# Reordering of the first-stage layer-norm statistics, the activation quantisation and the down-projection scale across the Pool, Vector and Scalar streams

A Trainium2 kernel in raw Bass, reviewed for correctness before it was run.

## The reference

~~~python
import numpy as np
import jax
import jax.numpy as jnp
def _softmax(x, axis=-1):
    return jax.nn.softmax(x, axis=axis)
def _gelu(x):
    return jax.nn.gelu(x, approximate=True)
def _silu(x):
    return jax.nn.silu(x)
def _sigmoid(x):
    return jax.nn.sigmoid(x)
def _layernorm(x, axis=-1, eps=1e-05):
    m = jnp.mean(x, axis=axis, keepdims=True)
    v = jnp.var(x, axis=axis, keepdims=True)
    return (x - m) / jnp.sqrt(v + eps)
def _scatter_add(tgt, idx, src, axis=0):
    return tgt.at[idx].add(src)
def _segment_sum(src, seg, n):
    return jax.ops.segment_sum(src, seg, n)
kernel_name = 'mk_flamingo_gated_d2_seqx_r8_effa5f'
def setup_inputs(seed: int=0):
    np.random.seed(seed)
    _w = jnp.asarray
    def _rec_inputs():
        import jax
        import jax.numpy as jnp
        _rk = jax.random.key(seed)
        x = -0.000125 + 0.9999 * jax.random.normal(jax.random.fold_in(_rk, 1), (8, 128, 256), jnp.float32)
        _lenS = 128 - jax.random.randint(jax.random.fold_in(_rk, 7), (8,), 0, max(1, 128 // 4) + 1, jnp.int32)
        _lenS2 = 128 - jax.random.randint(jax.random.fold_in(_rk, 8), (8,), 0, max(1, 128 // 4) + 1, jnp.int32)
        _ctx_2048P = jax.random.normal(jax.random.fold_in(_rk, 11), (8, 16, 256), jnp.float32)
        _ctx_2048c = jax.random.dirichlet(jax.random.fold_in(_rk, 511), 0.3 * jnp.ones((16,), jnp.float32), (8, 128))
        _ctx_2048t = jnp.einsum('bsk,bkd->bsd', _ctx_2048c, _ctx_2048P)
        _ctx_2048t = _ctx_2048t * jax.lax.rsqrt(jnp.mean(jnp.square(_ctx_2048t)) + 1e-12) * 0.953939
        ctx_2048 = -0.000514642 + 1.00011 * (_ctx_2048t + 0.3 * jax.random.normal(jax.random.fold_in(_rk, 611), (8, 128, 256), jnp.float32))
        _validS = jnp.arange(128)[None, :] < _lenS[:, None]
        _validS2 = jnp.arange(128)[None, :] < _lenS2[:, None]
        _causal = jnp.tril(jnp.ones((128, 128), dtype=bool))
        mask_BxS2_bk0 = jnp.logical_not(jnp.broadcast_to(_validS2[:, :], (8, 128)))
        mask_BxS2_ik0 = jnp.where(jnp.broadcast_to(_validS2[:, :], (8, 128)), 0, 1).astype(jnp.int32)
        _g = jax.random.normal(jax.random.fold_in(_rk, 9001), (2, 2), jnp.float32)
        _g = jnp.sign(_g) * jnp.maximum(jnp.abs(_g), 1.0) + (_g == 0) * 1.0
        g_xattn = _g[0]
        g_ffn = _g[1]
        return (x, ctx_2048, mask_BxS2_bk0, mask_BxS2_ik0, g_xattn, g_ffn)
    x, ctx_2048, mask_BxS2_bk0, mask_BxS2_ik0, g_xattn, g_ffn = _rec_inputs()
    def _L0_xattn_setup():
        import jax, jax.numpy as jnp
        import numpy as np
        key = jax.random.key(seed)
        k1, k2, k3 = jax.random.split(key, 3)
        B, S, D, M = (8, 256, 256, 128)
        hidden_states = jax.random.normal(k1, (B, S, D), dtype=jnp.float32)
        memory_tokens = jax.random.normal(k2, (B, M, D), dtype=jnp.float32)
        memory_mask = jax.random.randint(k3, (B, M), 0, 2).astype(jnp.bool_)
        return {'hidden_states': hidden_states, 'memory_tokens': memory_tokens, 'memory_mask': memory_mask}
    _L0_xattn_all = _L0_xattn_setup()
    _L0_xattn_in = {k: v for k, v in _L0_xattn_all.items() if k in ()}
    del _L0_xattn_all
    def _L0_ffn_setup():
        import jax, jax.numpy as jnp
        import numpy as np
        D_MODEL = 256
        D_FF = 1024
        GSIZE = 64
        ACT_BITS = 8
        QB = 2 ** (ACT_BITS - 1) - 1
        EPS = 1e-05
        def _ste(x, q):
            return x + jax.lax.stop_gradient(q - x)
        def _quant_weight_1b(w):
            scale = jnp.mean(jnp.abs(w))
            return _ste(w, jnp.sign(w) * scale)
        def _quant_act(x):
            shp = x.shape
            xg = x.reshape(shp[:-1] + (shp[-1] // GSIZE, GSIZE))
            s = jnp.clip(jnp.max(jnp.abs(xg), axis=-1, keepdims=True), EPS, None)
            q = jnp.round(jnp.clip(xg * (QB / s), -QB, QB)) * (s / QB)
            return _ste(x, q.reshape(shp))
        def _bitlinear(x, w):
            return _quant_act(x) @ _quant_weight_1b(w).T
        key = jax.random.key(seed)
        kx, k1, k2, k3 = jax.random.split(key, 4)
        x = jax.random.normal(kx, (4, 256, D_MODEL), dtype=jnp.float32)
        w1 = jax.random.normal(k1, (D_FF, D_MODEL), dtype=jnp.float32) * 0.02
        w2 = jax.random.normal(k2, (D_FF, D_MODEL), dtype=jnp.float32) * 0.02
        w3 = jax.random.normal(k3, (D_MODEL, D_FF), dtype=jnp.float32) * 0.02
        return {'x': x, 'w1': w1, 'w2': w2, 'w3': w3}
    _L0_ffn_all = _L0_ffn_setup()
    _L0_ffn_in = {k: v for k, v in _L0_ffn_all.items() if k in ('w1', 'w2', 'w3')}
    del _L0_ffn_all
    def _L1_xattn_setup():
        import jax, jax.numpy as jnp
        import numpy as np
        import math
        H = 256
        NH = 16
        HD = H // NH
        EPS_LN = 1e-05
        RES_SCALE_MAX = 0.3
        def _nan_clean(x, lim=10000.0):
            return jnp.nan_to_num(x, nan=0.0, posinf=lim, neginf=-lim)
        key = jax.random.key(seed)
        ks = jax.random.split(key, 12)
        B, S, T = (4, 256, 32)
        std = 1.0 / math.sqrt(H)
        return {'hidden_states': jax.random.normal(ks[0], (B, S, H), jnp.float32), 'audio_tokens': jax.random.normal(ks[1], (B, T, H), jnp.float32), 'attention_mask': jax.random.randint(ks[2], (B, T), 0, 2, jnp.int32), 'Wq': jax.random.normal(ks[3], (H, H), jnp.float32) * std, 'bq': jnp.zeros((H,), jnp.float32), 'Wk': jax.random.normal(ks[4], (H, H), jnp.float32) * std, 'bk': jnp.zeros((H,), jnp.float32), 'Wv': jax.random.normal(ks[5], (H, H), jnp.float32) * std, 'bv': jnp.zeros((H,), jnp.float32), 'Wo': jax.random.normal(ks[6], (H, H), jnp.float32) * std, 'bo': jnp.zeros((H,), jnp.float32), 'ln_gamma': jnp.ones((H,), jnp.float32), 'ln_beta': jnp.zeros((H,), jnp.float32), 'residual_scale': jnp.float32(0.05)}
    _L1_xattn_all = _L1_xattn_setup()
    _L1_xattn_in = {k: v for k, v in _L1_xattn_all.items() if k in ('Wq', 'bq', 'Wk', 'bk', 'Wv', 'bv', 'Wo', 'bo', 'ln_gamma', 'ln_beta', 'residual_scale')}
    del _L1_xattn_all
    def _L1_ffn_setup():
        import jax, jax.numpy as jnp
        import numpy as np
        DIM_IN = 256
        DIM_HIDDEN = 1024
        key = jax.random.key(seed)
        k_x, k_g, k_u, k_d = jax.random.split(key, 4)
        s_in = 1.0 / np.sqrt(DIM_IN)
        s_hid = 1.0 / np.sqrt(DIM_HIDDEN)
        x = jax.random.normal(k_x, (4, 256, DIM_IN), dtype=jnp.float32)
        w_gate = jax.random.uniform(k_g, (DIM_HIDDEN, DIM_IN), jnp.float32, -s_in, s_in)
        w_up = jax.random.uniform(k_u, (DIM_HIDDEN, DIM_IN), jnp.float32, -s_in, s_in)
        w_down = jax.random.uniform(k_d, (DIM_IN, DIM_HIDDEN), jnp.float32, -s_hid, s_hid)
        return {'x': x, 'w_gate': w_gate, 'w_up': w_up, 'w_down': w_down}
    _L1_ffn_all = _L1_ffn_setup()
    _L1_ffn_in = {k: v for k, v in _L1_ffn_all.items() if k in ('w_gate', 'w_up', 'w_down')}
    del _L1_ffn_all
    return {'x': x, 'ctx_2048': ctx_2048, 'mask_BxS2_bk0': mask_BxS2_bk0, 'mask_BxS2_ik0': mask_BxS2_ik0, 'g_xattn': g_xattn, 'g_ffn': g_ffn, 'L0_ffn_w1': _L0_ffn_in['w1'], 'L0_ffn_w2': _L0_ffn_in['w2'], 'L0_ffn_w3': _L0_ffn_in['w3'], 'L1_xattn_Wq': _L1_xattn_in['Wq'], 'L1_xattn_bq': _L1_xattn_in['bq'], 'L1_xattn_Wk': _L1_xattn_in['Wk'], 'L1_xattn_bk': _L1_xattn_in['bk'], 'L1_xattn_Wv': _L1_xattn_in['Wv'], 'L1_xattn_bv': _L1_xattn_in['bv'], 'L1_xattn_Wo': _L1_xattn_in['Wo'], 'L1_xattn_bo': _L1_xattn_in['bo'], 'L1_xattn_ln_gamma': _L1_xattn_in['ln_gamma'], 'L1_xattn_ln_beta': _L1_xattn_in['ln_beta'], 'L1_xattn_residual_scale': _L1_xattn_in['residual_scale'], 'L1_ffn_w_gate': _L1_ffn_in['w_gate'], 'L1_ffn_w_up': _L1_ffn_in['w_up'], 'L1_ffn_w_down': _L1_ffn_in['w_down']}
def reference(x, ctx_2048, mask_BxS2_bk0, mask_BxS2_ik0, g_xattn, g_ffn, L0_ffn_w1, L0_ffn_w2, L0_ffn_w3, L1_xattn_Wq, L1_xattn_bq, L1_xattn_Wk, L1_xattn_bk, L1_xattn_Wv, L1_xattn_bv, L1_xattn_Wo, L1_xattn_bo, L1_xattn_ln_gamma, L1_xattn_ln_beta, L1_xattn_residual_scale, L1_ffn_w_gate, L1_ffn_w_up, L1_ffn_w_down):
    import jax
    import jax.numpy as jnp
    def _L0_xattn_ref(hidden_states, memory_tokens, memory_mask):
        import jax, jax.numpy as jnp
        import numpy as np
        B, S, D = hidden_states.shape
        scale = 1.0 / jnp.sqrt(jnp.asarray(D, hidden_states.dtype))
        scores = jnp.einsum('bsd,bmd->bsm', hidden_states, memory_tokens) * scale
        neg_inf = jnp.asarray(-1e+30, scores.dtype)
        scores = jnp.where(memory_mask[:, None, :], scores, neg_inf)
        attn = jax.nn.softmax(scores, axis=-1)
        readout = jnp.einsum('bsm,bmd->bsd', attn, memory_tokens)
        valid_b = jnp.any(memory_mask, axis=-1)
        out = jnp.where(valid_b[:, None, None], readout, jnp.zeros_like(readout))
        return out
    def _L0_ffn_ref(x, w1, w2, w3):
        import jax, jax.numpy as jnp
        import numpy as np
        D_MODEL = 256
        D_FF = 1024
        GSIZE = 64
        ACT_BITS = 8
        QB = 2 ** (ACT_BITS - 1) - 1
        EPS = 1e-05
        def _ste(x, q):
            return x + jax.lax.stop_gradient(q - x)
        def _quant_weight_1b(w):
            scale = jnp.mean(jnp.abs(w))
            return _ste(w, jnp.sign(w) * scale)
        def _quant_act(x):
            shp = x.shape
            xg = x.reshape(shp[:-1] + (shp[-1] // GSIZE, GSIZE))
            s = jnp.clip(jnp.max(jnp.abs(xg), axis=-1, keepdims=True), EPS, None)
            q = jnp.round(jnp.clip(xg * (QB / s), -QB, QB)) * (s / QB)
            return _ste(x, q.reshape(shp))
        def _bitlinear(x, w):
            return _quant_act(x) @ _quant_weight_1b(w).T
        h = jax.nn.silu(_bitlinear(x, w1)) * _bitlinear(x, w2)
        return _bitlinear(h, w3)
    def _L1_xattn_ref(hidden_states, audio_tokens, attention_mask, Wq, bq, Wk, bk, Wv, bv, Wo, bo, ln_gamma, ln_beta, residual_scale):
        import jax, jax.numpy as jnp
        import numpy as np
        import math
        H = 256
        NH = 16
        HD = H // NH
        EPS_LN = 1e-05
        RES_SCALE_MAX = 0.3
        def _nan_clean(x, lim=10000.0):
            return jnp.nan_to_num(x, nan=0.0, posinf=lim, neginf=-lim)
        B, S, _ = hidden_states.shape
        T = audio_tokens.shape[1]
        hs = _nan_clean(hidden_states).astype(jnp.float32)
        at = _nan_clean(audio_tokens).astype(jnp.float32)
        def proj(x, W, b, L):
            y = x @ W.T + b
            return y.reshape(B, L, NH, HD).transpose(0, 2, 1, 3)
        q = _nan_clean(proj(hs, Wq, bq, S))
        k = _nan_clean(proj(at, Wk, bk, T))
        v = _nan_clean(proj(at, Wv, bv, T))
        scale = max(math.sqrt(HD), 1e-08)
        scores = jnp.einsum('bhsd,bhtd->bhst', q, k) / scale
        scores = jnp.clip(scores, -50.0, 50.0)
        scores = jnp.nan_to_num(scores, nan=0.0, posinf=50.0, neginf=-50.0)
        attend = (attention_mask.astype(jnp.float32) > 0.5)[:, None, None, :]
        scores = jnp.where(attend, scores, -10000.0)
        scores = jnp.clip(scores, -50.0, 50.0)
        probs = jax.nn.softmax(scores, axis=-1)
        probs = jnp.nan_to_num(probs, nan=0.0, posinf=1.0, neginf=0.0)
        probs = probs / (probs.sum(axis=-1, keepdims=True) + 1e-08)
        ctx = jnp.einsum('bhst,bhtd->bhsd', probs, v)
        ctx = ctx.transpose(0, 2, 1, 3).reshape(B, S, H)
        delta = _nan_clean(ctx @ Wo.T + bo)
        rs = jnp.clip(residual_scale, 0.0, RES_SCALE_MAX)
        delta = rs * delta
        mu = delta.mean(axis=-1, keepdims=True)
        var = jnp.mean((delta - mu) ** 2, axis=-1, keepdims=True)
        delta = (delta - mu) / jnp.sqrt(var + EPS_LN) * ln_gamma + ln_beta
        return delta
    def _L1_ffn_ref(x, w_gate, w_up, w_down):
        import jax, jax.numpy as jnp
        import numpy as np
        DIM_IN = 256
        DIM_HIDDEN = 1024
        gate = jnp.einsum('bsd,hd->bsh', x, w_gate)
        up = jnp.einsum('bsd,hd->bsh', x, w_up)
        gated = jax.nn.silu(gate) * up
        return jnp.einsum('bsh,dh->bsd', gated, w_down)
    x = x + jnp.tanh(g_xattn[0]) * _L0_xattn_ref(_layernorm(x, axis=-1), ctx_2048, mask_BxS2_bk0)
    x = x + jnp.tanh(g_ffn[0]) * _L0_ffn_ref(_layernorm(x, axis=-1), L0_ffn_w1, L0_ffn_w2, L0_ffn_w3)
    x = x + jnp.tanh(g_xattn[1]) * _L1_xattn_ref(_layernorm(x, axis=-1), ctx_2048, mask_BxS2_ik0, L1_xattn_Wq, L1_xattn_bq, L1_xattn_Wk, L1_xattn_bk, L1_xattn_Wv, L1_xattn_bv, L1_xattn_Wo, L1_xattn_bo, L1_xattn_ln_gamma, L1_xattn_ln_beta, L1_xattn_residual_scale)
    x = x + jnp.tanh(g_ffn[1]) * _L1_ffn_ref(_layernorm(x, axis=-1), L1_ffn_w_gate, L1_ffn_w_up, L1_ffn_w_down)
    return x
_drawn_inputs = setup_inputs
def setup_inputs(seed=0):
    import zlib
    import numpy as np
    out = dict(_drawn_inputs(seed))
    spreads = {'g_ffn': (-1.0, 0.6),
     'L1_xattn_bq': (0.0, 0.279),
     'L1_xattn_bk': (0.0, 0.8),
     'L1_xattn_bv': (0.0, 0.1),
     'L1_xattn_bo': (0.0, 0.1),
     'L1_xattn_ln_gamma': (1.0, 0.2),
     'L1_xattn_ln_beta': (0.0, 0.1)}
    factors = {'L0_ffn_w1': 5.587, 'L0_ffn_w2': 5.087, 'L0_ffn_w3': 5.126}
    for name, (base, spread) in spreads.items():
        noise = np.random.default_rng([zlib.crc32(name.encode()), seed]).standard_normal(out[name].shape)
        drawn = base * np.exp(spread * noise) if base else spread * noise
        out[name] = jnp.asarray(drawn.astype(out[name].dtype))
    for name, factor in factors.items():
        out[name] = (out[name] * factor).astype(out[name].dtype)
    return out
~~~

## The kernel before

This version passed the check below.

Parts that the change does not touch are left out, as marked.

~~~python
import math
from contextlib import ExitStack
import concourse.bass as bass
from concourse import mybir
P = 128
NT = 8
D = 256
DC = D // P
FF = 1024
FC = FF // P
HALF = FF // 2
GS = 64
NH = 16
HD = D // NH
HB32 = 32
CT4 = P // HB32
HPC = P // HD
TG = 512
NG = NT * P // TG
TPG = TG // P
QB = 127.0
Q_EPS = 1e-5
LN_EPS = 1e-5
NEG = 1e30
MAGIC = 1.5 * 2.0 ** 23
CLIP = 50.0
EXP_HI = math.exp(CLIP)
EXP_LO = math.exp(-CLIP)
RES_MAX = 0.3
WARMUPS = 14
KV_PARTS = (("k", 0), ("v", 0), ("k", 1), ("k", 2), ("v", 1), ("k", 3), ("v", 2), ("v", 3))
KV_AT = (1, 2, 2, 3, 4, 5, 6, 7)
SIGN_ORDER = (0, 2, 4, 6, 1, 3, 5, 7)
SIGN_AT = {3: (0, 1, 2), 4: (3, 4), 5: (5, 6), 6: (7, 8), 7: (9, 10, 11)}
ABS_AT = {3: (0, 1), 4: (2, 3), 5: (4,), 6: (5, 6), 7: (7,)}
# ... lines 36 to 39 left out
ALU = mybir.AluOpType
ACT = mybir.ActivationFunctionType
AX = mybir.AxisListType
# ... lines 43 to 50 left out
def gated_block(nc, x, ctx, ctx_t, mask_b, mask_i, scalars, w0_in, w3_0, wqkvo, bq, bk, bv, bo,
                gamma, beta, w1_in, wd_1, ident_in, heads_in, out):
    with ExitStack() as stack:
        def sb(name, shape, dt=F32):
            return stack.enter_context(nc.sbuf_tensor(name, shape, dt))
        def sem(name):
            return stack.enter_context(nc.semaphore(name))
        X = sb("X", [P, NT, D])
        CTX = sb("CTX", [P, NT, D])
        CTXT = sb("CTXT", [P, DC, NT * P])
        MASK8 = sb("MASK8", [P, NT, P], U8)
        KTA = sb("KTA", [P, NT, DC, P])
        MASKI = sb("MASKI", [P, NT], I32)
        SC_HI = sb("SC_HI", [P, NT])
        GATES = sb("GATES", [P, 5])
        TANHG = sb("TANHG", [P, 4])
        VG = sb("VG", [P, NT])
        ident = sb("ident", [P, P])
        HM = sb("HM", [P, HPC])
        ONES = sb("ONES", [P, P])
        WARM = sb("WARM", [P, 1])
        MHALF = sb("MHALF", [P, 1])
        WRAW = sb("WRAW", [P, 3, DC * FF])
        SGN = sb("SGN", [P, 3, DC * FF], F32R)
        ABSP = sb("ABSP", [P, NT + 4])
        ABSS = sb("ABSS", [P, 3])
        WSC = sb("WSC", [P, 3])
        WHI = sb("WHI", [P, 3, DC * FF], F32R)
        WLO = sb("WLO", [P, 3, DC * FF], F32R)
        WQK = sb("WQK", [P, 4, DC, D])
        BQ = sb("BQ", [P, DC])
        BK = sb("BK", [P, DC])
        BV = sb("BV", [P, D])
        BO = sb("BO", [P, D])
        GAM = sb("GAM", [P, D])
        BET = sb("BET", [P, D])
        RES = sb("RES", [P, 1])
        ST = sb("ST", [P, 2, 6])
        STA = sb("STA", [P, NT, 6])
        MVS = sb("MVS", [P, NT, 2])
        RSTD = sb("RSTD", [P, NT])
# ... lines 92 to 97 left out
        XH = sb("XH", [P, 2, D])
        HT = sb("HT", [P, 2, DC, P])
        QM = sb("QM", [P, 2, DC, 2, P])
        AB = QM[:].rearrange("p b c e n -> p (b c e) n")
        SM = AB[:, 0:2, :]
        NMX = sb("NMX", [P, 2])
        EX = AB[:, 2:4, :]
        SUM = sb("SUM", [P, 2])
        RC = sb("RC", [P, 1])
        RR = sb("RR", [P, 1])
        ET = AB[:, 4:6, :]
        NMB = sb("NMB", [P, NT])
        NEG1 = sb("NEG1", [P, 1])
        C127 = sb("C127", [P, 1])
        XN = sb("XN", [P, 2, D // GS, GS + 1])
        XSD = sb("XSD", [P, 2, 4])
        XR = sb("XR", [P, 4])
        XRS = sb("XRS", [P, 4])
        XV = sb("XV", [P, D // GS + 1, GS + 1])
        XW = sb("XW", [P, D + GS])
        XQ = sb("XQ", [P, 2, D])
        XQH = sb("XQH", [P, 2, DC, P], F32R)
        XQL = sb("XQL", [P, 2, DC, P], F32R)
        SIL = sb("SIL", [P, 2, HALF])
        HBQ = sb("HBQ", [P, 4, FF])
        HB = sb("HB", [P, 2, FF // GS, GS + 1])
        MASKB = HBQ[:, 0, :].rearrange("p (t n) -> p t n", t=NT)
        HSD = sb("HSD", [P, 2, FF // GS])
        HR = sb("HR", [P, 2, FF // GS])
        HQ = HBQ[:, 2:4, :]
        HQH = sb("HQH", [P, FC, P], F32R)
        HQL = sb("HQL", [P, FC, P], F32R)
        V1 = sb("V1", [P, 2, NH, HB32])
        SEL = sb("SEL", [P, 2 * CT4, HB32])
        SPREAD = sb("SPREAD", [P, 2 * DC, P])
        VA = CTX
        PAR = sb("PAR", [P, 2])
        BQM = sb("BQM", [P, DC, 2])
        PR = HBQ[:].rearrange("p (b a) n -> p b (a n)", b=2)
        RD = sb("RD", [P, P // 2])
        C_OUT = HB[:].rearrange("p b g s -> p (b g s)")[:, 0:6 * D].rearrange("p (k n) -> p k n",
                                                                              k=6)
        OT, DL, XD, PV, D1, D2 = (C_OUT[:, k, :] for k in range(6))
        HTH = SGN[:, 0, :].rearrange("p (c n) -> p c n", c=DC)
        HTL = SGN[:, 1, :].rearrange("p (c n) -> p c n", c=DC)
        GUH = SGN[:, 2, 0:2 * TG].rearrange("p (b n) -> p b n", b=2)
        GUL = SGN[:, 2, 2 * TG:4 * TG].rearrange("p (b n) -> p b n", b=2)
        SG = SIL
        GU = QM[:].rearrange("p b c e n -> p b (c e n)")
        PB = [stack.enter_context(nc.psum_tensor(f"PB{i}", [P, 512], F32)) for i in range(8)]
# ... lines 148 to 166 left out
        def head_at(h):
            c, j, e = h // HPC, h % HPC // 2, h % 2
            return j * 4 * P + (2 * c + e) * P
        ld = {n: sem("ld_" + n) for n in ("x", "x2", "ctxt", "ctxt2", "ctx", "ctx2", "mask", "small",
                                          "ident", "w0", "w0b", "w3", "qk", "kv", "bk", "bias",
                                          "w1", "wd")}
        set_act, set_dve, set_pool = sem("set_act"), sem("set_dve"), sem("set_pool")
        set_pad = sem("set_pad")
        set_a = sem("set_a")
# ... lines 176 to 181 left out
        x_done = sem("x_done")
        ln_done = sem("ln_done")
        nm_x, xn_done = sem("nm_x"), sem("xn_done")
        xt_done = sem("xt_done")
# ... lines 186 to 246 left out
        def _(pool):
            nc.gpsimd.memset(MHALF[:], -0.5).then_inc(set_pool, 1)
            nc.gpsimd.memset(ONES[:], 1.0).then_inc(set_pool, 1)
            nc.gpsimd.memset(NEG1[:], -1.0).then_inc(set_pad, 1)
            nc.gpsimd.memset(C127[:], QB).then_inc(set_pad, 1)
            nc.gpsimd.memset(XN[:, :, :, GS:], Q_EPS).then_inc(set_pad, 1)
            nc.gpsimd.memset(HB[:, :, :, GS:], Q_EPS).then_inc(set_pad, 1)
            nc.gpsimd.memset(XV[:, D // GS:, :], 0.0).then_inc(set_pad, 1)
            nc.gpsimd.memset(V1[:], 0.0).then_inc(set_pool, 1)
            nc.gpsimd.memset(SEL[:], 0.0).then_inc(set_pool, 1)
            pool.wait_ge(set_pool, 4)
            for r in range(2 * CT4):
                nc.gpsimd.memset(SEL[:, r, r:r + 1], 1.0).then_inc(set_pool, 1)
            nc.gpsimd.memset(SEL[:, 0, 2 * CT4:], 1.0).then_inc(set_pool, 1)
            def rstd(t, m):
                pool.wait_ge(ve_ready, m + 3)
                nc.gpsimd.tensor_tensor(RSTD[:, bass.ds(t, 1)], MVS[:, bass.ds(t, 1), 1],
                                        MHALF[:], ALU.pow).then_inc(rstd_ready, 1)
            pool.wait_ge(set_pool, 1)
            for half in range(2):
                ts = slice(half * NT // 2, (half + 1) * NT // 2)
                pool.wait_ge(ve_ready, half + 1)
                nc.gpsimd.tensor_tensor(RSTD[:, ts], MVS[:, ts, 1],
                                        MHALF[:].broadcast_to([P, NT // 2]), ALU.pow
                                        ).then_inc(rstd_ready, 1)
            def norm_a(t, p):
                pool.wait_ge(xt_done, t - 1)
                pool.wait_ge(rstd_ready, 1 if t < NT // 2 else 2)
                nc.gpsimd.tensor_scalar(XH[:, p, :], X[:, t, :], MVS[:, t, 0:1],
                                        RSTD[:, t:t + 1], ALU.subtract, ALU.mult
                                        ).then_inc(ln_done, 1)
            def x_offset(t):
                nc.gpsimd.tensor_tensor(NMB[:, t:t + 1], MVS[:, t, 0:1], NEG1[:], ALU.mult
                                        ).then_inc(nm_x, 1)
                pool.wait_ge(nm_x, 2 * t + 1)
                pool.wait_ge(rstd_ready, t + 3)
                nc.gpsimd.tensor_tensor(NMB[:, t:t + 1], NMB[:, t:t + 1], RSTD[:, t:t + 1],
                                        ALU.mult).then_inc(nm_x, 1)
            def spread_rows(c, half):
                at = 4 * c + half
                rows = ident[:].rearrange("p (j s) -> p j s", s=HB32)[:, :, at:at + 3:2]
                nc.gpsimd.tensor_copy(
                    SPREAD[:, 2 * c + half, :].rearrange("p (j e d) -> p j e d", e=2, d=HD),
                    rows.unsqueeze(3).broadcast_to([P, CT4, 2, HD])).then_inc(set_spread, 1)
            x_groups = [P, D // GS, GS]
            def x_view(buf):
                return buf.rearrange("p (g s) -> p g s", s=GS)
            def x_factor(t):
                pool.wait_ge(b_xd, 5 * t + 2)
                nc.gpsimd.tensor_tensor(XRS[:], XR[:], C127[:].broadcast_to([P, D // GS]),
                                        ALU.mult).then_inc(b_xd, 1)
            def x_scale(t, p):
                x_factor(t)
                pool.wait_ge(b_xd, 5 * t + 3)
                nc.gpsimd.tensor_tensor(XV[:, 0:D // GS, 0:GS], XN[:, p, :, 0:GS],
                                        XRS[:].unsqueeze(2).broadcast_to(x_groups), ALU.mult
                                        ).then_inc(b_xd, 1)
            def x_quantised(t, p):
                pool.wait_ge(b_xd, 5 * t + 5)
                pool.wait_ge(xt_done, NT + t - 1)
                nc.gpsimd.tensor_tensor(x_view(XQ[:, p, :]), x_view(XW[:, 0:D]),
                                        XSD[:, p, :].unsqueeze(2).broadcast_to(x_groups),
                                        ALU.mult).then_inc(b_xq, 1)
            def step_a(t, p):
                if live(t + 2):
                    norm_a(t + 2, p)
                if live(t - 2):
                    rstd(t - 2, t - 2)
                    x_offset(t - 2)
                if t == 6:
                    x_scale(0, 0)
                if t == 7:
                    x_quantised(0, 0)
                    x_scale(1, 1)
            pool.wait_ge(set_pad, 5)
            for t in range(NT + 2):
                step_a(t, t % 2)
            x_quantised(1, 1)
            pool.wait_ge(ld["ident"], 16)
            for c in range(DC):
                for half in range(2):
                    spread_rows(c, half)
            def halves(buf, p, half):
                return buf[:, p, half * HALF:(half + 1) * HALF].rearrange("p (g s) -> p g s",
                                                                          s=GS)
            def spread(buf, p, half):
                g = HALF // GS
                return buf[:, p, half * g:(half + 1) * g].unsqueeze(2).broadcast_to([P, g, GS])
            def scale_h(t, p, half):
                pool.wait_ge(b_r, 2 * t + half + 1)
                h = h_part(p, half)
                nc.gpsimd.tensor_tensor(h, h, spread(HR, p, half), ALU.mult).then_inc(b_v, 1)
            def quantised_h(t, p, half):
                need(pool, b_ht, 2 * t - 3 + half)
                pool.wait_ge(b_w, 4 * t + 2 * half + 2)
                nc.gpsimd.tensor_tensor(halves(HQ, p, half), h_part(p, half),
                                        spread(HSD, p, half), ALU.mult).then_inc(b_hq, 1)
            def w_lo_slice(j):
                pool.wait_ge(w_hi, 2 * j + 2)
                for part in up_down(j):
                    nc.gpsimd.tensor_tensor(part(WLO), part(WRAW), part(WHI).bitcast(F32),
                                            ALU.subtract).then_inc(w_lo, 1)
            def step_b(t, p):
                if live(t - 1):
                    scale_h(t - 1, 1 - p, 1)
                if live(t + 2):
                    x_scale(t + 2, p)
                if live(t - 3):
                    rstd(t - 3, t - 3 + NT)
# ... lines 356 to 358 left out
                if live(t + 2):
                    x_quantised(t + 2, p)
                quantised_h(t, p, 0)
            pipeline(step_b, lag=0)
            def v_tile(t, p):
                for e in range(2):
                    need(pool, c_pv, t - 1)
                    nc.gpsimd.tensor_tensor(
                        V1[:, p, :, :].rearrange("p (g e) d -> p g e d", e=2)[
# ... lines 368 to 370 left out
                        BV[:].rearrange("p (g e d) -> p g e d", e=2, d=HD)[:, :, e, :],
                        ALU.add).then_inc(c_v, 1)
            def step_c(t, p):
                if live(t - 2):
                    pool.wait_ge(c_ve, t - 1)
                    nc.gpsimd.tensor_tensor(RSTD2[:], VE2[:], MHALF[:], ALU.pow
                                            ).then_inc(c_r2, 1)
                    pool.wait_ge(c_r2, t - 1)
                    nc.gpsimd.tensor_tensor(OFF2[:], NM2[:], RSTD2[:], ALU.mult
                                            ).then_inc(c_of, 1)
# ... lines 381 to 384 left out
                if live(t - 2):
                    pool.wait_ge(c_d1, t - 1)
                    nc.gpsimd.tensor_tensor(D2, D1, GAM[:], ALU.mult).then_inc(c_d2, 1)
                    pool.wait_ge(c_d2, t - 1)
                    pool.wait_ge(c_xb, t - 1)
                    nc.gpsimd.tensor_tensor(X[:, t - 2, :], X[:, t - 2, :], D2, ALU.add
                                            ).then_inc(x_done, 1)
                if live(t):
                    pool.wait_ge(ln_done, t + 1 + NT)
                    nc.gpsimd.tensor_tensor(X[:, t, :], X[:, t, :], BET[:], ALU.add
                                            ).then_inc(c_xb, 1)
            scale_h(NT - 1, 1, 1)
            rstd(NT - 3, 2 * NT - 3)
            quantised_h(NT - 1, 1, 1)
            pool.wait_ge(set_c, 1)
            pool.wait_ge(set_pool, 3)
            pool.wait_ge(c_vo, 4)
            v_tile(0, 0)
            rstd(NT - 2, 2 * NT - 2)
# ... lines 404 to 413 left out
        def _(dve):
# ... lines 415 to 420 left out
            def stats_eps(t, m):
                dve.wait_ge(mv_ready, m + 1)
                nc.vector.tensor_scalar(MVS[:, t, 1:2], MVS[:, t, 1:2], LN_EPS, None, ALU.add
                                        ).then_inc(ve_ready, 1)
            def stats(t, p, m):
                stats_sum(t, p, m)
                stats_mean(t, p, m)
                stats_eps(t, m)
            def norm(t, p, stage):
                n = t + stage * NT
                need(dve, xt_done, n - 1)
                if stage == 0:
                    dve.wait_ge(rstd_ready, 1)
                else:
                    dve.wait_ge(rstd_ready, n - NT + 3)
                nc.vector.tensor_scalar(XH[:, p, :], X[:, t, :], MVS[:, bass.ds(t, 1), 0],
                                        RSTD[:, bass.ds(t, 1)], ALU.subtract, ALU.mult
                                        ).then_inc(ln_done, 1)
            for half in range(2):
                ts = range(half * NT // 2, (half + 1) * NT // 2)
                dve.wait_ge(ld[("x", "x2")[half]], 16)
                for t in ts:
                    nc.vector.bn_stats(STA[:, t, :], X[:, t, :]).then_inc(st_in, 1)
                for t in ts:
                    dve.wait_ge(st_in, t + 1)
                    nc.vector.bn_aggr(MVS[:, t, :], STA[:, t, :]).then_inc(mv_in, 1)
                dve.wait_ge(mv_in, ts[-1] + 1)
                th = slice(ts[0], ts[-1] + 1)
                nc.vector.tensor_scalar(MVS[:, th, 1], MVS[:, th, 1], LN_EPS, None, ALU.add
                                        ).then_inc(ve_ready, 1)
                if half == 0:
                    norm(0, 0, 0)
                    norm(1, 1, 0)
                    dve.wait_ge(ld["mask"], 16)
                    nc.vector.tensor_scalar(MASKB, MASK8[:], -1.0, NEG, ALU.add, ALU.mult
                                            ).then_inc(set_dve, 1)
            def valid_gate():
                dve.wait_ge(set_dve, 1)
                nc.vector.tensor_reduce(VG[:], MASKB, AX.X, ALU.max).then_inc(set_dve, 1)
                dve.wait_ge(set_dve, 2)
                dve.wait_ge(set_act, 1)
                nc.vector.tensor_scalar(VG[:], VG[:], -0.5, TANHG[:, 0:1], ALU.is_gt, ALU.mult
                                        ).then_inc(set_a, 1)
            def step_a(t, p):
                if live(t):
                    dve.wait_ge(a_sc, t + 1)
                    need(dve, a_ex, t - 1)
                    nc.vector.scalar_tensor_tensor(
                        out=SM[:, p, :], in0=PB[2 + p][:, 0:P], scalar=1.0 / math.sqrt(D),
                        in1=MASKB[:, t, :], op0=ALU.mult, op1=ALU.add).then_inc(a_mk, 1)
                if live(t - 1):
                    dve.wait_ge(a_ex, t)
                    nc.vector.reciprocal(RC[:], SUM[:, 1 - p:2 - p]).then_inc(a_rc, 1)
                if live(t - 1):
                    dve.wait_ge(a_rc, 2 * t - 1)
                    if t == 1:
                        dve.wait_ge(set_a, 1)
                    nc.vector.tensor_scalar(RR[:], RC[:], VG[:, t - 1:t], None, ALU.mult
                                            ).then_inc(a_rc, 1)
                if live(t):
                    dve.wait_ge(a_mk, t + 1)
                    nc.vector.tensor_reduce(NMX[:, p:p + 1], SM[:, p, :], AX.X, ALU.max,
                                            negate=True).then_inc(a_mx, 1)
                if live(t - 1):
                    dve.wait_ge(a_rc, 2 * t)
                    dve.wait_ge(a_ro, t)
                    nc.vector.scalar_tensor_tensor(
                        out=X[:, t - 1, :], in0=PB[7 - p][:, 0:D], scalar=RR[:],
                        in1=X[:, t - 1, :], op0=ALU.mult, op1=ALU.add).then_inc(x_done, 1)
                if live(t - 2):
                    stats_mean(t - 2, p, t - 2)
                if live(t - 1):
                    stats_sum(t - 1, 1 - p, t - 1)
                if live(t - 2):
                    stats_eps(t - 2, t - 2)
                if t == 0:
                    valid_gate()
                if t - 1 in KV_AT:
                    for n in range(len(KV_PARTS)):
                        if KV_AT[n] == t - 1 and KV_PARTS[n][0] == "v":
                            v_out(n)
                if t == 3:
                    dve.wait_ge(ld["w0"], 16)
                if t == 5:
                    dve.wait_ge(ld["w0b"], 16)
                for k in ABS_AT.get(t, ()):
                    nc.vector.tensor_reduce(ABSP[:, k:k + 1], flat(WRAW)[:, k * 512:(k + 1) * 512],
                                            AX.X, ALU.add, apply_absolute_value=True
                                            ).then_inc(w_abs1, 1)
                if t in (6, 7):
                    x_round(t - 6)
                if t in (5, 6):
                    x_absmax(t - 5, t - 5)
                    x_recip(t - 5)
                if t == NT:
                    lo_x(0, 0)
            dve.wait_ge(set_dve, 1)
            def v_out(n):
                i = KV_PARTS[n][1]
                dve.wait_ge(c_kv, n + 1)
                nc.vector.tensor_copy(VA[:, 2 * i:2 * i + 2, :],
                                      PB[5][:].rearrange("p (t n) -> p t n", t=2)
                                      ).then_inc(c_vo, 1)
            def x_absmax(t, p):
                dve.wait_ge(xn_done, t + 1)
                need(dve, b_xq, t - 1)
                nc.vector.tensor_reduce(XSD[:, p, :], XN[:, p, :, :], AX.X, ALU.max,
                                        apply_absolute_value=True).then_inc(b_xd, 1)
            def x_recip(t):
                dve.wait_ge(b_xd, 5 * t + 1)
                nc.vector.reciprocal(XR[:], XSD[:, t % 2, :]).then_inc(b_xd, 1)
            def x_round(t):
                dve.wait_ge(b_xd, 5 * t + 4)
                need(dve, b_xq, t)
                nc.vector.tensor_scalar(XW[:], XV[:, :, 0:GS], MAGIC, -MAGIC, ALU.add, ALU.add
                                        ).then_inc(b_xd, 1)
            def lo_x(t, p):
# ... lines 538 to 555 left out
            def h_absmax(t, p, half):
                dve.wait_ge(b_h, 2 * t + half + 1)
                nc.vector.tensor_reduce(HSD[:, p, h_groups(half)], HB[:, p, h_groups(half), :],
                                        AX.X, ALU.max, apply_absolute_value=True
                                        ).then_inc(b_am, 1)
            def h_recip(t, p, half):
# ... lines 562 to 564 left out
            def update_b(u, p):
                dve.wait_ge(b_y, 2 * u + 2)
                nc.vector.scalar_tensor_tensor(
                    out=X[:, u, :], in0=PB[7][:, 0:D], scalar=WSC[:, 2:3], in1=X[:, u, :],
                    op0=ALU.mult, op1=ALU.add).then_inc(x_done, 1)
            def lo_h(u, k):
                dve.wait_ge(b_hh, 2 * u + k + 1)
                js = slice(4 * k, 4 * k + 4)
                nc.vector.tensor_tensor(HQL[:, js, :].rearrange("p c n -> p (c n)"), PB[5 + k][:],
                                        HQH[:, js, :].rearrange("p c n -> p (c n)").bitcast(F32),
                                        ALU.subtract).then_inc(b_hl, 1)
            def down_scale():
                dve.wait_ge(wsum3, 2)
                nc.vector.tensor_scalar(WSC[:, 2:3], PB[7][:, D:D + 1], 1.0 / (D * FF * QB),
                                        TANHG[:, 2:3], ALU.mult, ALU.mult).then_inc(wsc3, 1)
            def step_b(t, p):
                u = t + 2
                if live(u):
                    x_absmax(u, p)
                    x_recip(u)
                h_product(t, p, 0)
                h_absmax(t, p, 0)
                h_recip(t, p, 0)
                if live(t - 1):
                    lo_h(t - 1, 0)
                if live(t - 2):
                    update_b(t - 2, p)
                if live(t + 1):
                    lo_x(t + 1, 1 - p)
                if live(u):
                    x_round(u)
                if live(t - 2):
                    stats_sum(t - 2, p, t - 2 + NT)
                h_product(t, p, 1)
                if live(t - 2):
                    stats_mean(t - 2, p, t - 2 + NT)
                h_absmax(t, p, 1)
                if live(t - 2):
                    stats_eps(t - 2, t - 2 + NT)
                h_recip(t, p, 1)
                if live(t - 1):
                    lo_h(t - 1, 1)
                if t == 0:
                    dve.wait_ge(w_abs, 4)
                    nc.vector.tensor_reduce(ABSS[:, 2:3], ABSP[:, NT:NT + 4], AX.X, ALU.add
                                            ).then_inc(wsum3, 1)
                if t == 1:
                    down_scale()
                prepare_c(t)
            def prepare_c(t):
                if t == 3:
                    dve.wait_ge(ld["bias"], 16 * 7)
                    nc.vector.tensor_reduce(PAR[:], HM[:].rearrange("p (j e) -> p e j", e=2), AX.X,
                                            ALU.add).then_inc(set_q, 1)
                    nc.vector.tensor_scalar(SC_HI[:], MASKI[:], 0.5, None, ALU.is_gt
                                            ).then_inc(set_dve, 1)
                    nc.vector.tensor_scalar(RES[:], GATES[:, 4:5], 0.0, RES_MAX, ALU.max, ALU.min
                                            ).then_inc(set_dve, 1)
                if t == 4:
                    dve.wait_ge(set_q, 1)
                    nc.vector.tensor_tensor(BQM[:], BQ[:].unsqueeze(2).broadcast_to([P, DC, 2]),
                                            PAR[:].unsqueeze(1).broadcast_to([P, DC, 2]), ALU.mult
                                            ).then_inc(set_q, 1)
                    dve.wait_ge(set_dve, 4)
                    nc.vector.tensor_scalar(SC_HI[:], SC_HI[:], EXP_HI, EXP_LO, ALU.mult, ALU.max
                                            ).then_inc(set_dve, 1)
                    nc.vector.tensor_scalar(BO[:], BO[:], RES[:], None, ALU.mult
                                            ).then_inc(set_dve, 1)
                if t == 5:
                    nc.vector.tensor_scalar(GAM[:], GAM[:], TANHG[:, 1:2], None, ALU.mult
                                            ).then_inc(set_dve, 1)
                    nc.vector.tensor_scalar(BET[:], BET[:], TANHG[:, 1:2], None, ALU.mult
                                            ).then_inc(set_c, 1)
                if t >= 6:
                    norm(t - 6, t - 6, 2)
            dve.wait_ge(w_abs1, NT)
            nc.vector.tensor_reduce(ABSS[:, 0:2], ABSP[:, 0:NT].rearrange("p (m k) -> p m k", m=2),
                                    AX.X, ALU.add).then_inc(wsum, 1)
            dve.wait_ge(wsum, 2)
            nc.vector.tensor_scalar(WSC[:, 0:2], PB[5][:, 0:2], 1.0 / (D * FF * QB), None, ALU.mult
                                    ).then_inc(wsc, 1)
            dve.wait_ge(wsc, 1)
            pipeline(step_b, lag=0)
            dve.wait_ge(set_dve, 7)
            lo_h(NT - 1, 0)
            update_b(NT - 2, 0)
# ... lines 651 to 678 left out
            def step_c(t, p):
# ... lines 680 to 684 left out
                if live(t + 2):
                    norm(t + 2, p, 2)
                if live(t - 3):
                    norm_d(t - 3)
# ... lines 689 to 695 left out
                if live(t):
                    dve.wait_ge(c_ex, 4 * t + 4)
                    nc.vector.tensor_scalar(PR[:, p, :], PR[:, p, :], SC_HI[:, bass.ds(t, 1)],
                                            EXP_LO, ALU.min, ALU.max).then_inc(c_p, 1)
                if live(t - 3):
                    lo_d(t - 3)
# ... lines 702 to 704 left out
                if live(t - 1):
                    dve.wait_ge(c_dl, t)
                    need(dve, c_d1, t - 1)
                    nc.vector.scalar_tensor_tensor(
                        out=DL, in0=PB[5][:, 0:D], scalar=RES[:], in1=BO[:],
                        op0=ALU.mult, op1=ALU.add).then_inc(c_de, 1)
                    dve.wait_ge(c_de, t)
                    nc.vector.bn_stats(ST2[:], DL).then_inc(c_st, 1)
# ... lines 713 to 716 left out
                    nc.vector.tensor_scalar(NM2[:], MV2[:, 0:1], -1.0, None, ALU.mult
                                            ).then_inc(c_nm, 1)
                    nc.vector.tensor_scalar(VE2[:], MV2[:, 1:2], LN_EPS, None, ALU.add
                                            ).then_inc(c_ve, 1)
                if t == NT:
# ... lines 722 to 726 left out
            def update_d(g):
                for k in range(TPG):
# ... lines 729 to 733 left out
                    nc.vector.scalar_tensor_tensor(
                        out=X[:, t, :], in0=down_bank(g, k), scalar=TANHG[:, 3:4],
                        in1=X[:, t, :], op0=ALU.mult, op1=ALU.add).then_inc(x_done, 1)
            for n in range(2, NG * FC):
                gu_d(n)
# ... lines 739 to 743 left out
                if n == 2:
                    stats(NT - 1, 1, 3 * NT - 1)
                if n >= FC and n % FC == 1:
                    update_d(n // FC - 1)
            update_d(NG - 1)
        @block.scalar
        def _(act):
            act.dma_start(GATES[:], scalars.partition_broadcast(P)).then_inc(ld["small"], 16)
            act.dma_start(MASK8[:], mask_b.partition_broadcast(P)).then_inc(ld["mask"], 16)
            act.dma_start(ident[:], ident_in).then_inc(ld["ident"], 16)
            act.wait_ge(ld["small"], 16)
# ... lines 755 to 775 left out
            def k_out(n):
# ... lines 777 to 781 left out
                nc.scalar.activation(KTA[:, 4 * g:4 * g + 4, hc, :],
                                     PB[4][:].rearrange("p (t n) -> p t n", t=4),
                                     ACT.Identity, bias=BK[:, hc:hc + 1]).then_inc(c_ko, 1)
            def norm_x(t, p):
                act.wait_ge(nm_x, 2 * t + 2)
                need(act, b_xd, 5 * (t - 2) + 4)
# ... lines 788 to 791 left out
            def step_a(t, p):
# ... lines 793 to 796 left out
                    nc.scalar.activation(EX[:, p, :], SM[:, p, :], ACT.Exp,
                                         bias=NMX[:, p:p + 1], accum_out=SUM[:, p:p + 1]
                                         ).then_inc(a_ex, 1)
                    act.wait_ge(a_te, t + 1)
                    need(act, a_ro, t - 1)
                    nc.scalar.copy(ET[:, p, :], PB[2 + p][:, P:2 * P]).then_inc(a_et, 1)
                if live(t + 2):
                    copy_ht(t + 2, p, p, xt_done, a_sc, a_ht)
                if t - 1 in KV_AT:
                    for n in range(len(KV_PARTS)):
                        if KV_AT[n] == t - 1 and KV_PARTS[n][0] == "k":
                            k_out(n)
                if t == 3:
                    act.wait_ge(ld["w0"], 16)
                    act.wait_ge(ld["w0b"], 16)
                if t == 6:
                    act.wait_ge(ld["w3"], 16)
                if 4 <= t <= 6:
                    norm_x(t - 4, t % 2)
                for k in SIGN_AT.get(t, ()):
                    sign_slice(k)
            def hi_x(t, p):
                act.wait_ge(xt_done, t + NT + 1)
                need(act, b_gu, 2 * (t - 1))
                nc.scalar.copy(XQH[:, p, :, :].rearrange("p c n -> p (c n)"), PB[4][:, 0:D]
                               ).then_inc(b_xh, 1)
            copy_ht(0, 0, 0, xt_done, a_sc, a_ht)
            copy_ht(1, 1, 1, xt_done, a_sc, a_ht)
            act.wait_ge(set_pad, 5)
            for t in range(NT):
                step_a(t, t % 2)
            hi_x(0, 0)
            def hi_slice(j):
                if j == 0:
                    act.wait_ge(ld["w1"], 16)
                    act.wait_ge(ld["wd"], 16)
# ... lines 833 to 860 left out
            def step_b(t, p):
# ... lines 862 to 879 left out
                if live(t + 3):
                    norm_x(t + 3, 1 - p)
                if 2 <= t <= 6:
                    hi_slice(t - 2)
# ... lines 884 to 955 left out
        def _(pe):
# ... lines 957 to 966 left out
            def xt_a(t, p):
                pe.wait_ge(ln_done, t + 1)
                need(pe, a_ht, t - 1)
                transpose_x(XH[:, p, :], p, xt_done)
# ... lines 971 to 1037 left out
            def gate_up(t, p, half):
# ... lines 1039 to 1042 left out
                for m in range(2):
                    for c in range(DC):
                        for k, part in enumerate((XQH, XQL)):
                            mm = nc.tensor.matmul(
                                PB[2 * half + m][:], part[:, p, c, :], sgn(m, c, a, b),
                                start=(c == 0 and k == 0), stop=(c == DC - 1 and k == 1))
                mm.then_inc(b_gu, 1)
            def down_b(u, k):
                if u == 0 and k == 0:
                    pe.wait_ge(w_sgn, NT + 4)
                    pe.wait_ge(wsc3, 1)
# ... lines 1054 to 1056 left out
                for j in range(4 * k, 4 * k + 4):
                    for i, part in enumerate((HQH, HQL)):
                        mm = nc.tensor.matmul(PB[7][:, 0:D], part[:, j, :], sgn3(j),
                                              start=(j == 0 and i == 0),
                                              stop=(j == FC - 1 and i == 1))
                mm.then_inc(b_y, 1)
            def transpose_hq(u, p, k):
# ... lines 1064 to 1072 left out
            def xt_c(t, p):
                pe.wait_ge(ln_done, t + 1 + NT)
                need(pe, c_qm, 4 * t)
                transpose_x(XH[:, p, :], 4, xt_done)
# ... lines 1077 to 1205 left out
            def gate_up_d(n):
# ... lines 1207 to 1214 left out
                for m in range(2):
                    terms = ((HTH, WHI), (HTL, WHI), (HTH, WLO))
                    for c in range(DC):
                        for i, (act_part, w_part) in enumerate(terms):
                            mm = nc.tensor.matmul(
                                PB[2 * b + m][:], wcol(w_part, m, c, j),
                                act_part[:, c, g * TG:(g + 1) * TG],
                                start=(c == 0 and i == 0), stop=(c == DC - 1 and i == 2))
                mm.then_inc(d_gu, 1)
            def down_d(n):
# ... lines 1225 to 1229 left out
                for k in range(TPG):
                    ts = slice(k * P, (k + 1) * P)
                    terms = ((GUH, WHI), (GUH, WLO), (GUL, WHI))
                    for i, (act_part, w_part) in enumerate(terms):
                        mm = nc.tensor.matmul(
                            down_bank(g, k), act_part[:, b, ts], wdown(w_part, j),
                            start=(j == 0 and i == 0 and k % 2 == 0),
                            stop=(j == FC - 1 and i == 2), skip_group_check=True)
                    if j == FC - 1 and k == 1:
                        mm.then_inc(d_sum, 1)
                mm.then_inc(d_dn, 1)
# ... lines 1241 to 1248 left out
def kernel(**inputs):
# ... lines 1250 to 1254 left out
    args = [nc.dram_tensor(n, a.shape, mybir.dt.from_np(a.dtype), kind="ExternalInput").ap()
            for n, a in arrays.items()]
    out = nc.dram_tensor("out_dram", (NT, P, D), F32, kind="ExternalOutput").ap()
# ... lines 1258 to 1290 left out
~~~

## The change

The change shortens the start of the first attention stage. Only the first four tiles' statistics precede the first scores, and the second four move into Vector's first step while Pool normalises tiles 2 and 3 early. The quantisation chain for the first feed-forward tiles starts one step sooner on Scalar, Vector and Pool. The scale of the down projection is computed after the first half product of tile 1, so that TensorE waits less for it.

~~~diff
--- before.py
+++ after.py
@@ -262,16 +262,17 @@
                 pool.wait_ge(ve_ready, m + 3)
                 nc.gpsimd.tensor_tensor(RSTD[:, bass.ds(t, 1)], MVS[:, bass.ds(t, 1), 1],
                                         MHALF[:], ALU.pow).then_inc(rstd_ready, 1)
             pool.wait_ge(set_pool, 1)
-            for half in range(2):
+            def half_rstd(half):
                 ts = slice(half * NT // 2, (half + 1) * NT // 2)
                 pool.wait_ge(ve_ready, half + 1)
                 nc.gpsimd.tensor_tensor(RSTD[:, ts], MVS[:, ts, 1],
                                         MHALF[:].broadcast_to([P, NT // 2]), ALU.pow
                                         ).then_inc(rstd_ready, 1)
             def norm_a(t, p):
                 pool.wait_ge(xt_done, t - 1)
+                pool.wait_ge(ln_done, t)
                 pool.wait_ge(rstd_ready, 1 if t < NT // 2 else 2)
                 nc.gpsimd.tensor_scalar(XH[:, p, :], X[:, t, :], MVS[:, t, 0:1],
                                         RSTD[:, t:t + 1], ALU.subtract, ALU.mult
                                         ).then_inc(ln_done, 1)
@@ -307,22 +308,24 @@
                 nc.gpsimd.tensor_tensor(x_view(XQ[:, p, :]), x_view(XW[:, 0:D]),
                                         XSD[:, p, :].unsqueeze(2).broadcast_to(x_groups),
                                         ALU.mult).then_inc(b_xq, 1)
             def step_a(t, p):
-                if live(t + 2):
+                if t in (6, 7):
+                    x_quantised(t - 6, t - 6)
+                if t in (5, 6):
+                    x_scale(t - 5, t - 5)
+                if t >= 2 and live(t + 2):
                     norm_a(t + 2, p)
                 if live(t - 2):
                     rstd(t - 2, t - 2)
                     x_offset(t - 2)
-                if t == 6:
-                    x_scale(0, 0)
-                if t == 7:
-                    x_quantised(0, 0)
-                    x_scale(1, 1)
+            half_rstd(0)
+            norm_a(2, 0)
+            norm_a(3, 1)
+            half_rstd(1)
             pool.wait_ge(set_pad, 5)
             for t in range(NT + 2):
                 step_a(t, t % 2)
-            x_quantised(1, 1)
             pool.wait_ge(ld["ident"], 16)
             for c in range(DC):
                 for half in range(2):
                     spread_rows(c, half)
@@ -435,9 +438,9 @@
                     dve.wait_ge(rstd_ready, n - NT + 3)
                 nc.vector.tensor_scalar(XH[:, p, :], X[:, t, :], MVS[:, bass.ds(t, 1), 0],
                                         RSTD[:, bass.ds(t, 1)], ALU.subtract, ALU.mult
                                         ).then_inc(ln_done, 1)
-            for half in range(2):
+            def stats_half(half):
                 ts = range(half * NT // 2, (half + 1) * NT // 2)
                 dve.wait_ge(ld[("x", "x2")[half]], 16)
                 for t in ts:
                     nc.vector.bn_stats(STA[:, t, :], X[:, t, :]).then_inc(st_in, 1)
@@ -447,21 +450,21 @@
                 dve.wait_ge(mv_in, ts[-1] + 1)
                 th = slice(ts[0], ts[-1] + 1)
                 nc.vector.tensor_scalar(MVS[:, th, 1], MVS[:, th, 1], LN_EPS, None, ALU.add
                                         ).then_inc(ve_ready, 1)
-                if half == 0:
-                    norm(0, 0, 0)
-                    norm(1, 1, 0)
-                    dve.wait_ge(ld["mask"], 16)
-                    nc.vector.tensor_scalar(MASKB, MASK8[:], -1.0, NEG, ALU.add, ALU.mult
-                                            ).then_inc(set_dve, 1)
-            def valid_gate():
-                dve.wait_ge(set_dve, 1)
-                nc.vector.tensor_reduce(VG[:], MASKB, AX.X, ALU.max).then_inc(set_dve, 1)
+            def gate_rows():
                 dve.wait_ge(set_dve, 2)
                 dve.wait_ge(set_act, 1)
                 nc.vector.tensor_scalar(VG[:], VG[:], -0.5, TANHG[:, 0:1], ALU.is_gt, ALU.mult
                                         ).then_inc(set_a, 1)
+            stats_half(0)
+            dve.wait_ge(ld["mask"], 16)
+            nc.vector.tensor_scalar(MASKB, MASK8[:], -1.0, NEG, ALU.add, ALU.mult
+                                    ).then_inc(set_dve, 1)
+            norm(0, 0, 0)
+            norm(1, 1, 0)
+            dve.wait_ge(set_dve, 1)
+            nc.vector.tensor_reduce(VG[:], MASKB, AX.X, ALU.max).then_inc(set_dve, 1)
             def step_a(t, p):
                 if live(t):
                     dve.wait_ge(a_sc, t + 1)
                     need(dve, a_ex, t - 1)
@@ -493,9 +496,10 @@
                     stats_sum(t - 1, 1 - p, t - 1)
                 if live(t - 2):
                     stats_eps(t - 2, t - 2)
                 if t == 0:
-                    valid_gate()
+                    stats_half(1)
+                    gate_rows()
                 if t - 1 in KV_AT:
                     for n in range(len(KV_PARTS)):
                         if KV_AT[n] == t - 1 and KV_PARTS[n][0] == "v":
                             v_out(n)
@@ -506,16 +510,15 @@
                 for k in ABS_AT.get(t, ()):
                     nc.vector.tensor_reduce(ABSP[:, k:k + 1], flat(WRAW)[:, k * 512:(k + 1) * 512],
                                             AX.X, ALU.add, apply_absolute_value=True
                                             ).then_inc(w_abs1, 1)
-                if t in (6, 7):
-                    x_round(t - 6)
                 if t in (5, 6):
-                    x_absmax(t - 5, t - 5)
-                    x_recip(t - 5)
+                    x_round(t - 5)
+                if t in (4, 5):
+                    x_absmax(t - 4, t - 4)
+                    x_recip(t - 4)
                 if t == NT:
                     lo_x(0, 0)
-            dve.wait_ge(set_dve, 1)
             def v_out(n):
                 i = KV_PARTS[n][1]
                 dve.wait_ge(c_kv, n + 1)
                 nc.vector.tensor_copy(VA[:, 2 * i:2 * i + 2, :],
@@ -582,8 +585,10 @@
                 if live(u):
                     x_absmax(u, p)
                     x_recip(u)
                 h_product(t, p, 0)
+                if t == 1:
+                    down_scale()
                 h_absmax(t, p, 0)
                 h_recip(t, p, 0)
                 if live(t - 1):
                     lo_h(t - 1, 0)
@@ -607,10 +612,8 @@
                 if t == 0:
                     dve.wait_ge(w_abs, 4)
                     nc.vector.tensor_reduce(ABSS[:, 2:3], ABSP[:, NT:NT + 4], AX.X, ALU.add
                                             ).then_inc(wsum3, 1)
-                if t == 1:
-                    down_scale()
                 prepare_c(t)
             def prepare_c(t):
                 if t == 3:
                     dve.wait_ge(ld["bias"], 16 * 7)
@@ -810,10 +813,10 @@
                     act.wait_ge(ld["w0"], 16)
                     act.wait_ge(ld["w0b"], 16)
                 if t == 6:
                     act.wait_ge(ld["w3"], 16)
-                if 4 <= t <= 6:
-                    norm_x(t - 4, t % 2)
+                if 3 <= t <= 5:
+                    norm_x(t - 3, (t - 3) % 2)
                 for k in SIGN_AT.get(t, ()):
                     sign_slice(k)
             def hi_x(t, p):
                 act.wait_ge(xt_done, t + NT + 1)
~~~

## The check

The check is the build for the chip, then a run in the instruction-level simulator with its race detector on. The run must end, and the outputs must be finite and agree with the reference within bounds. The ways it can end:

A. it passes
B. a data race: two accesses to the same memory (SBUF, PSUM or DRAM) that nothing orders, a PSUM bank conflict among them
C. a semaphore race: a wait that different increments can meet, or an increment or clear that is not ordered with a wait and can change what the wait sees
D. deadlock or hang: instructions wait on each other for ever, whether the build finds the cycle, the simulator stops, or the run times out
E. NaN or inf turns up in an output or on the way
F. wrong values: finite, but they differ from the reference by more than the check allows
G. a read of memory that was never written or still holds another tile's data, or an access out of bounds
H. the build refuses the kernel: no space, an operand or instruction that the hardware rules do not allow, or a check of the builder such as low-precision accumulation
I. the chip stops the program with an error

## The review, before the run

**`ln_done`, the semaphore with two writers.** Vector raises it twice in `norm(0)` and `norm(1)`, and Pool raises it for tiles 2 to 7. Previously Pool ran both RSTD halves first, and the second one's `ve_ready` wait put `norm(1)` ahead of `norm_a(2)`. That order is gone, since `norm_a(2, 0)` now precedes `half_rstd(1)`. The new `pool.wait_ge(ln_done, t)` replaces it: tile 2 needs count 2, which only Vector's two norms can supply. Tile 3 needs 3, and so on. TensorE's `ln_done >= t + 1` keeps its meaning.

**Start-up cycle.** `half_rstd(1)` needs `ve_ready >= 2`, which now comes from `stats_half(1)` in Vector step 0, after `a_sc >= 1`. Tiles 0 and 1 come from Vector, and Pool supplies tiles 2 and 3 before it blocks. Tile 4 cannot be wanted before the first scores, because `need(pe, a_ht, t - 1)` ties it to the copy in Scalar step 0. No cycle.

**Statistics and RSTD.** `ve_ready` still counts half 0, half 1, then `stats_eps(0)` as 3, all from Vector. `norm_a(2)` and `norm_a(3)` use columns of half 0 only. `norm_a(4)` waits for `rstd_ready >= 2`, which also covers the `x2` load. The MVS columns written in Vector step 0 (4 to 7) are disjoint from those Pool is reading.

**XH reuse.** `xt_done >= t - 1` is unchanged and protects each half.

**Mask and gate.** `set_dve` is 1 after MASKB and 2 after VG. The wait for 1 before the VG reduction also covers later MASKB reads, so the removed wait is redundant. `gate_rows` waits for 2, and RR still waits for `set_a`.

**Quantisation counts (`b_xd`, five per tile).**
- Vector step 4: absmax 0, reciprocal 0 (1, 2).
- Pool step 5: factor, scale (3, 4).
- Vector step 5: round 0 (5), then absmax 1, reciprocal 1 (6, 7).
- Pool step 6: quantise 0, then factor and scale 1 (8, 9).
- Vector step 6: round 1 (10), with `b_xq >= 1` already met.
- Pool step 7: quantise 1.

Each wait has its producer earlier in the chain. Scalar supplies `norm_x(0)` in step 3, where `nm_x >= 2` comes from Pool step 2. `norm_x(2)` in step 5 waits for `b_xd >= 4`, so XN[0] is overwritten only after `x_scale(0)`. The parity `(t - 3) % 2` is right.

**Pool step 5.** `x_scale(0)` now precedes `norm_a(7)`. It needs the end of Vector step 4, but Pool step 4 already waited there for `stats_eps(2)`. The extra dependency is only the weight load and Scalar step 3. `x_quantised(0)` needs `xt_done >= 7`, and `x_quantised(1)` needs 8. `norm_a(6)` and `norm_a(7)` ran in Pool steps 4 and 5.

**Buffers.** XN, XSD, XR, XRS, XV, XW and XQ are separate allocations, not the aliases in QM or HBQ, so starting early overwrites nothing live. XV is rewritten after `b_xd >= 7`, and XW after `b_xq >= 1`.

**`down_scale`, the least trusted place.** It now runs after `h_product(1, p, 0)` and waits for `wsum3 >= 2`. The first count is Vector's at the end of step 0. The second must come from TensorE's ones matmul, whose position is not shown. That matmul must not sit behind work needing Vector's remaining step 1, such as `h_recip(1, p, 0)` or `lo_h(0, 0)`. It necessarily precedes `down_b(0, 0)`, which waits for `wsc3`. Gate/up of tile 1 and the transposes of tile 2 depend on Vector step 0 results. The second half's transpose of tile 0 is the only doubtful predecessor, through the hidden Pool order of `scale_h` and `quantised_h`. Bank 7 stays safe: the `wsc3` wait keeps TensorE out while Vector reads it, and `update_b` follows through `b_y`.

**Numerics.** Every operation and operand is unchanged; only the order moves.

Chances: A 86%, B 3%, C 3%, D 5%, E 0.5%, F 1%, G 0.5%, H 0.5%, I 0.5%.

Forecast: A.

## The result

The version passed the check.

## An earlier try

An earlier version of this change failed with a semaphore race:

~~~text
SemaphoreRace: Pool (I-113) increments semaphore 133:ln_done from 2 to 3 and is not ordered after PE (I-1988)'s wait for it >= 2, which can be met by DVE (I-514) (incremented it to 2) and also by this update: on hardware the wait may pass after either.
~~~

From that version to this one:

~~~diff
--- before.py
+++ after.py
@@ -265,18 +265,19 @@
             pool.wait_ge(set_pool, 1)
             def half_rstd(half):
                 ts = slice(half * NT // 2, (half + 1) * NT // 2)
                 pool.wait_ge(ve_ready, half + 1)
                 nc.gpsimd.tensor_tensor(RSTD[:, ts], MVS[:, ts, 1],
                                         MHALF[:].broadcast_to([P, NT // 2]), ALU.pow
                                         ).then_inc(rstd_ready, 1)
             def norm_a(t, p):
                 pool.wait_ge(xt_done, t - 1)
+                pool.wait_ge(ln_done, t)
                 pool.wait_ge(rstd_ready, 1 if t < NT // 2 else 2)
                 nc.gpsimd.tensor_scalar(XH[:, p, :], X[:, t, :], MVS[:, t, 0:1],
                                         RSTD[:, t:t + 1], ALU.subtract, ALU.mult
                                         ).then_inc(ln_done, 1)
             def x_offset(t):
                 nc.gpsimd.tensor_tensor(NMB[:, t:t + 1], MVS[:, t, 0:1], NEG1[:], ALU.mult
                                         ).then_inc(nm_x, 1)
                 pool.wait_ge(nm_x, 2 * t + 1)
                 pool.wait_ge(rstd_ready, t + 3)
~~~

## Why

**`ln_done`, decided by two runs.** Vector makes the first two increments, in `norm(0, 0, 0)` and `norm(1, 1, 0)`. Pool makes the next six, one per `norm_a` call for tiles 2 to 7. TensorE waits with `pe.wait_ge(ln_done, t + 1)`, so its wait for 2 belongs to tile 1.

In the old kernel, Pool took both RSTD halves before any `norm_a`. The second half waits for `ve_ready >= 2`, and Vector raised that after `norm(1, 1, 0)` in its own program. Tile 2's increment therefore came after tile 1's, with no wait written for the purpose.

The change puts `norm_a(2, 0)` ahead of `half_rstd(1)`, so that order is lost. What remains is `pool.wait_ge(xt_done, t - 1)`, which for tile 2 asks only that tile 0 has been transposed. That needs `ln_done >= 1`, not 2. Pool could then raise the count from 1 to 2 while `norm(1)` was still running, and TensorE could read `XH[:, 1, :]` too early.

The earlier try shows exactly this: Pool's increment "from 2 to 3" also "can be met" for the wait `>= 2`. In that run Vector did reach 2 first; the detector objected to what hardware might do. The printed difference is the single line `pool.wait_ge(ln_done, t)`. With it, tile 2 needs 2, which only Vector's two norms can supply. For later tiles the wait is met by Pool's own earlier increments.

**No cycle at the start.** In Vector's code, `norm(0)` and `norm(1)` stand before step 0, and `stats_half(1)` stands in step 0 after `dve.wait_ge(a_sc, t + 1)`. In Pool's code, `norm_a(2, 0)` and `norm_a(3, 1)` stand before `half_rstd(1)`, which waits for `ve_ready >= 2`. Tile 4's transpose waits, through `need(pe, a_ht, t - 1)`, for a copy that Scalar makes in its step 0 after the first Exp, so the first scores need no tile from Pool later than 3, and tiles 2 and 3 are issued before Pool waits for Vector's step 0. Placing `half_rstd(1)` first again would make Pool hold tiles 2 and 3 back until that step; whether it would hang was not run and depends on TensorE's order, which is not printed.

**`b_xd`, with two writers and five counts per tile.** For tile 0, Vector gives 1 and 2 in step 4, Pool 3 and 4 in step 5, Vector 5 in step 5. Tile 1's 6 and 7 follow in the same Vector step. This rests on `x_round(t - 5)` standing before `x_absmax(t - 4, t - 4)`: the round waits for `b_xd >= 4`, so tile 1's increments cannot slip in among tile 0's. Swapped, no printed wait would order `x_absmax(1, 1)` behind Pool's 3 and 4; unless the lines left out give that order, it would be the same kind of fault as on `ln_done` (not run).

Reuse is covered too. `XW` is rewritten only after `need(dve, b_xq, t)`, and `XN[:, 0]` only after `need(act, b_xd, 5 * (t - 2) + 4)`, which is 4 for tile 2.

**`set_dve`.** The wait for 1 now stands before the VG reduction, ahead of every later read of MASKB on Vector. The removed wait was redundant.

**`down_scale`.** TensorE's first down projection waits with `pe.wait_ge(wsc3, 1)`, so it does not write bank 7 while Vector reads column D there. Vector now blocks on `wsum3 >= 2` earlier in step 1. The run ended, so TensorE's part does not depend on what Vector does after that point; the lines that would show why are left out.

**Not settled.** Only the `ln_done` wait has been tested by its absence. The other orders were accepted by the passing run, and the printed code agrees with them as far as it goes. No timing is shown, so whether the start became shorter is unknown.

## On a chip

A simulator pass says nothing about whether the new order is faster. The Trainium skill's page "SBUF — State Buffer" says that Pool and certain Vector instructions lock each other out of a shared port pair for a whole instruction, so the earlier overlap of Pool and Vector has to be timed on a chip. No chip run is shown.

## The review in hindsight

The forecast was right, and the deciding step was the first one. The review saw that "the second one's `ve_ready` wait put `norm(1)` ahead of `norm_a(2)`", that this "order is gone", and that `pool.wait_ge(ln_done, t)` replaces it because tile 2 needs a count "which only Vector's two norms can supply". The earlier try failed for lack of just this line.

The start-up argument and the `b_xd` count also agree with the code. The count lists "round 0 (5), then absmax 1, reciprocal 1 (6, 7)" but does not say that this order within Vector's step is what, in the printed lines, keeps the two writers apart. Least trust went to `down_scale`, reasonably so: the TensorE lines that feed `wsum3` are not printed, and only the run closed that doubt.

## What to carry to other kernels

When work is moved on one engine, list the waits it used to stand behind; one of them may have ordered the increments of a semaphore that two engines raise, although it names another semaphore. For each such semaphore, check that each wait can be met by only one set of increments, as when every increment is ordered behind the one before it, not only that the totals match. A count that came out right in one simulated order is not enough: here the wait for 2 was met by the right engine, and the detector still rejected the version because the other engine could have met it.
